# A change to a kernel

A Trainium2 kernel in raw Bass. Each change is traced through the code before it is run; then its result is given, and at the end why.

## The inputs

From the reference program:

~~~python
kernel_name = 'mk_seq_postln_d1_jaxref_r8_22b9d2'
_drawn_inputs = setup_inputs
def setup_inputs(seed: int=0):
    np.random.seed(seed)
    _w = jnp.asarray
    def _L0_attn_setup():
        import jax, jax.numpy as jnp
        import numpy as np
        B, S, E, H = (8, 128, 128, 16)
        EPS = 0.001
        key = jax.random.key(seed)
        ks = jax.random.split(key, 5)
        x = jax.random.normal(ks[0], (B, S, E), dtype=jnp.float32)
        Wq = jax.random.normal(ks[1], (E, E), dtype=jnp.float32) * 0.02
        Wk = jax.random.normal(ks[2], (E, E), dtype=jnp.float32) * 0.02
        Wv = jax.random.normal(ks[3], (E, E), dtype=jnp.float32) * 0.02
        rel_table = jax.random.normal(ks[4], (2 * S - 1, H), dtype=jnp.float32) * 0.02
        gamma = jnp.ones((E,), dtype=jnp.float32)
        beta = jnp.zeros((E,), dtype=jnp.float32)
        return {'x': x, 'Wq': Wq, 'Wk': Wk, 'Wv': Wv, 'rel_table': rel_table, 'gamma': gamma, 'beta': beta}
    _L0_attn_in = _L0_attn_setup()
    def _L0_ffn_setup():
        import jax, jax.numpy as jnp
        import numpy as np
        TOP_K = 4
        key = jax.random.key(seed)
        ks = jax.random.split(key, 5)
        B, T, D = (2, 128, 128)
        P, PD = (32, 32)
        return {'x': jax.random.normal(ks[0], (B, T, D), dtype=jnp.float32), 'hasher_w': jax.random.normal(ks[1], (PD, D), dtype=jnp.float32) * 0.03, 'keys': jax.random.normal(ks[2], (P, PD), dtype=jnp.float32) * 0.1, 'values_down': jax.random.normal(ks[3], (P, D, PD), dtype=jnp.float32) * 0.01, 'values_up': jax.random.normal(ks[4], (P, PD, D), dtype=jnp.float32) * 0.01, 'scale': jnp.full((1,), 0.1, dtype=jnp.float32)}
    _L0_ffn_in = _L0_ffn_setup()
    _d = {'L0_attn_x': _L0_attn_in['x'], 'L0_attn_Wq': _L0_attn_in['Wq'], 'L0_attn_Wk': _L0_attn_in['Wk'], 'L0_attn_Wv': _L0_attn_in['Wv'], 'L0_attn_rel_table': _L0_attn_in['rel_table'], 'L0_attn_gamma': _L0_attn_in['gamma'], 'L0_attn_beta': _L0_attn_in['beta'], 'L0_ffn_hasher_w': _L0_ffn_in['hasher_w'], 'L0_ffn_keys': _L0_ffn_in['keys'], 'L0_ffn_values_down': _L0_ffn_in['values_down'], 'L0_ffn_values_up': _L0_ffn_in['values_up'], 'L0_ffn_scale': _L0_ffn_in['scale']}
    _x0 = _d['L0_attn_x']
    _d['L0_attn_x'] = jax.random.normal(jax.random.fold_in(jax.random.key(seed), 1), (4, 512, 128), dtype=_x0.dtype)
    del _x0
    return _d
def setup_inputs(seed=0):
    import zlib
    import numpy as np
    out = dict(_drawn_inputs(seed))
    spreads = {'L0_attn_gamma': (1.0, 0.2), 'L0_attn_beta': (0.0, 0.1)}
    factors = {'L0_attn_Wq': 8.0,
     'L0_attn_Wk': 8.0,
     'L0_ffn_hasher_w': 42.005,
     'L0_ffn_keys': 41.407,
     'L0_ffn_values_down': 44.173,
     'L0_ffn_values_up': 40.714}
    for name, (base, spread) in spreads.items():
        noise = np.random.default_rng([zlib.crc32(name.encode()), seed]).standard_normal(out[name].shape)
        drawn = base * np.exp(spread * noise) if base else spread * noise
        out[name] = jnp.asarray(drawn.astype(out[name].dtype))
    for name, factor in factors.items():
        out[name] = (out[name] * factor).astype(out[name].dtype)
    return out
~~~

## The kernel

This version passes the check below. Parts that the changes do not touch are left out, as marked.

~~~python
import concourse.bass as bass
from concourse import mybir
from contextlib import ExitStack
def bass_postln_attention_product_key_ffn(nc, x, w_q, w_k, w_v, rel_table, gamma, beta,
                                          hasher_w, keys, values_down, values_up, ffn_scale, out):
    F32, BF16 = mybir.dt.float32, mybir.dt.bfloat16
    ALU, ACT, AX = mybir.AluOpType, mybir.ActivationFunctionType, mybir.AxisListType
    B, S, E = x.shape
    H = rel_table.shape[1]
    D = E // H
    P = 128
    C = S // P
    J = 4
    G = H // J
    U = G * C
    NE, PD = keys.shape
    NJ = P // PD
    FJ = NE // NJ
    TOPK = 4
    PARTS = 3
    TERMS = PARTS * PARTS * D
    SHIFT_ROW = 96
    SCORE_SCALE = float(E) ** -0.5
    LEAD = 7
    HPB = S // H
    LAST = rel_table.shape[0] - 1
    NWIN = S
    TILE = 32
    EPS_ATTENTION, EPS_LN = 1e-3, 1e-5
    def constant_from(h):
        return min(max(-(-(LAST - S + HPB + HPB * h) // HPB), 0), H)
    CG = sum(constant_from((g + 1) * J - 1) == 0 for g in range(G))
    assert B % 2 == 0 and CG == G - 2
# ... lines 34 to 36 left out
    with ctx:
        def sb(name, shape, dt=F32):
            return ctx.enter_context(nc.sbuf_tensor(name, shape, dt))
        def pb(name, shape, dt=F32):
            return ctx.enter_context(nc.psum_tensor(name, shape, dt))
        def sem(name):
            return ctx.enter_context(nc.semaphore(name))
# ... lines 44 to 46 left out
        gamma_sb, beta_sb = sb("gamma_sb", [P, E]), sb("beta_sb", [P, E])
# ... lines 48 to 54 left out
        x_sb = sb("x_sb", [P, B, C, E])
# ... lines 56 to 68 left out
        attn = sb("attn", [P, C, E])
        bias_t = sb("bias_t", [P, 2, S])
        bias_v = sb("bias_v", [P, C, H, B, D])
        z = sb("z", [P, C, E])
        stats, mv = sb("stats", [P, C, 6]), sb("mv", [P, C, 2])
        veps, rstd = sb("veps", [P, C]), sb("rstd", [P, C])
        x1, x1_t = sb("x1", [P, C, E]), sb("x1_t", [P, S])
        sim, top = sb("sim", [P, C, NE]), sb("top", [P, C, 8])
        sdiff, sexp = sb("sdiff", [P, C, NE]), sb("sexp", [P, C, NE])
# ... lines 78 to 90 left out
        stack_dram = nc.dram_tensor("stack_dram", [B, 2, H, D * PARTS * PARTS, S], BF16, kind="Internal").ap()
        rel_dram = nc.dram_tensor("rel_dram", [NWIN + P // H, H], F32, kind="Internal").ap()
        w_dram = nc.dram_tensor("w_dram", [NE, C, P], F32, kind="Internal").ap()
        waits_met = sem("waits_met")
        consts_made, stack_set = sem("consts_made"), sem("stack_set")
        x_loaded = [sem(f"x_loaded{b}") for b in range(B)]
# ... lines 97 to 107 left out
        scores_ready, probs_ready, pv_done = sem("scores_ready"), sem("probs_ready"), sem("pv_done")
        sm_ready, max_ready = sem("sm_ready"), sem("max_ready")
        shift_chain, shift_split = sem("shift_chain"), sem("shift_split")
        v_ready, o_copied, rsum_ready = sem("v_ready"), sem("o_copied"), sem("rsum_ready")
        xb_ready = sem("xb_ready")
        misc_ready, misc_done, hidden_made = sem("misc_ready"), sem("misc_done"), sem("hidden_made")
        side_ready, side_done = sem("side_ready"), sem("side_done")
        dve_step, pool_step, act_step = sem("dve_step"), sem("pool_step"), sem("act_step")
        w_loaded = [sem(f"w_loaded{j}") for j in range(FJ)]
        weighed, tail_weighed = sem("weighed"), sem("tail_weighed")
        w_written, y_made, y_stored = sem("w_written"), sem("y_made"), sem("y_stored")
        JOBS = {0: ([], ["o3"]), 2: (["shift1"], []), 4: ([], ["o0"]), 5: ([], ["x1t"]),
                6: (["sim", "shift2"], ["down0"]), 7: ([], ["down1"]), 8: ([], ["o1", "down2"]),
                9: (["shift3"], ["wt", "down3"]), 10: ([], ["down4"]), 11: (["up0"], ["down5"]),
                12: (["up1", "up2"], ["down6"]), 13: (["up3", "up4"], ["down7"]),
                14: (["shift0", "up5"], ["o2", "up6", "up7"])}
        OWN = ("shift0", "shift1", "shift2", "shift3", "o0", "o1", "o2")
        SIDE = ("o3", "o0", "x1t", "sim", "o1", f"up{FJ - 1}")
        def is_misc(n):
            return n[:2] != "up" and n not in SIDE
        def is_kept(n):
            return is_misc(n) and n[:4] != "down"
        def is_side(n):
            return n in SIDE
        def here(n, attention, experts, more):
            return (attention if n in OWN else experts) and (more or n != "shift0")
        def job(t, name, counted):
            first, every, last, tail = (
                [n for u in sorted(JOBS) for half in JOBS[u] for n in half if here(n, *kind) and (counted(n) or n == name)]
                for kind in ((True, False, True), (True, True, True), (True, True, False), (False, True, False)))
            own = 1 if counted(name) else 0
            many = [len([n for n in names if counted(n)]) for names in (first, every, last)]
            prologue = 0 if counted is is_side else 1
            if isinstance(t, int) and t == 0:
                return prologue + first.index(name) + own
            if isinstance(t, int) and t == B:
                return prologue + many[0] + (B - 2) * many[1] + many[2] + tail.index(name) + own
            names = last if isinstance(t, int) and t == B - 1 else every
            return (t - 1) * many[1] + (prologue + many[0] + names.index(name) + own)
        def shift_job(t, g, counted):
            if g:
                return job(t, f"shift{g}", counted)
            return 1 if isinstance(t, int) and t == 0 else job(t - 1, "shift0", counted)
        TAIL_VECTOR = [j for j in range(FJ) if j % 3 != 2]
        TAIL_POOL = [j for j in range(FJ) if j % 3 == 2]
        def hidden_count(f, j):
            return f * FJ + (j + 1)
        def down_bank(t, j):
            return st_ps[:, j % 3, :] if isinstance(t, int) and t == B else mi_ps[:, :]
        def score_bank(k):
            return 1 if k == U * J - 1 else k % 3
        def scores_since(k):
            return next(n for n in range(1, 5) if score_bank((k - n) % (U * J)) == score_bank(k))
        DVE_STEPS = ["astats", "amv", "bstats", "bmv", "top", "above", "ties", "n_above", "rank", "keep", "mask",
                     "wexp", "wsum", "winv", "wscale", "w", "cstats", "cmv"]
        POOL_STEPS = ["bias", "aeps", "acentre", "apow", "ascale", "gamma", "resid", "beps", "bcentre", "bpow",
                      "bscale", "sdiff", "ceps", "ccentre", "cpow"]
        ACT_STEPS = ["tanh0", "sexp"] + [f"tanh{j}" for j in range(1, FJ)]
        def dve_at(f, name):
            return f * len(DVE_STEPS) + (DVE_STEPS.index(name) + 1)
        def pool_at(f, name):
            return f * len(POOL_STEPS) + (POOL_STEPS.index(name) + 1)
        def act_at(f, name):
            return f * len(ACT_STEPS) + (ACT_STEPS.index(name) + 1)
        def prep_banks(b):
            return [(st_ps[:, 0, :], st_ps[:, 1, :], st_ps[:, 2, :]), (ov_ps[:, :], mi_ps[:, :], si_ps[:, :])][b % 2]
        def bias_banks(g):
            return [(st_ps[:, 0, :], st_ps[:, 2, :]), (st_ps[:, 1, :], st_ps[:, 0, :])][(g - CG) % 2]
        def is0(t):
            return isinstance(t, int) and t == 0
        def apart(engine):
            engine.sem_inc(waits_met, 1)
        def rounds(engine, round_):
            round_(0, True, False, True)
            with engine.Fori(1, B - 1) as t:
                round_(t, True, True, True)
            round_(B - 1, True, True, False)
            round_(B, False, True, False)
        block = ctx.enter_context(nc.Block())
        @block.sync
        def _(sp):
            def load_slice(t, g):
                if not is0(t):
                    sp.wait_ge(scores_ready, (t - 1) * (J * U) + J * C * (g + 1))
                    apart(sp)
                for a, stack in enumerate((q_stack, k_stack)):
                    src = stack_dram[t, a, g * J:(g + 1) * J]
                    sp.dma_start(stack[0:TERMS, g * J:(g + 1) * J, :], src.rearrange("h r s -> r h s")) \
                      .then_inc(stack_loaded[g], 16)
            def load_shift(t, g):
                sp.wait_ge(misc_done, shift_job(t, g, is_kept))
                sp.dma_start(q_stack[SHIFT_ROW:SHIFT_ROW + PARTS, g * J:(g + 1) * J, :]
                             .rearrange("i h (c q) -> i (h c) q", c=C), shift_rows[:, :]).then_inc(shift_loaded[g], 16)
            sp.sem_inc(y_stored, 1)
            for b in range(B):
                sp.dma_start(x_sb[:, b], x[b].rearrange("(c p) e -> p c e", p=P)).then_inc(x_loaded[b], 16)
                if b == 0:
                    for dst, src in ((wq_sb, w_q), (wk_sb, w_k), (wv_sb, w_v)):
                        sp.dma_start(dst[:], src).then_inc(proj_loaded, 16)
            sp.dma_start(beta_sb[:], bass.AP(beta.tensor, 0, [[0, P], [1, E]])).then_inc(beta_loaded, 16)
            sp.dma_start(rel_dram[0:LAST + 1, :], rel_table).then_inc(rel_written, 16)
# ... lines 209 to 215 left out
            R = J * D
            for a in range(2):
                sp.wait_ge(prep_split, 3 * a + 3)
                rows = stack_dram[0, a, 0:J].rearrange("h (d i j) s -> (h d) i j s", i=PARTS, j=PARTS)
                for n in range(PARTS):
                    dst = rows[:, :, n, :] if a == 0 else rows[:, n, :, :]
                    sp.dma_start(dst, parts[0:R, 0, a]).then_inc(first_written, 16)
            sp.wait_ge(first_written, 2 * PARTS * 16)
            sp.wait_ge(stack_set, 2)
            load_slice(0, 0)
            for b in range(B):
                for a in range(2):
# ... lines 228 to 230 left out
                    for n in range(PARTS):
                        dst = rows[:, :, n, :] if a == 0 else rows[:, n, :, :]
                        sp.dma_start(dst, parts[h0 * D:, b, a]).then_inc(parts_written[b], 16)
                if b == 0:
                    sp.wait_ge(parts_written[0], 2 * PARTS * 16)
                    for g in range(1, G):
                        load_slice(0, g)
                    sp.dma_start(gamma_sb[:], bass.AP(gamma.tensor, 0, [[0, P], [1, E]])).then_inc(rows_loaded, 16)
                    sp.dma_start(scale_sb[:], bass.AP(ffn_scale.tensor, 0, [[0, P], [1, 1]])).then_inc(rows_loaded, 16)
                if b == B - 2:
                    load_shift(0, 0)
            sp.dma_start(down_sb[:], values_down.rearrange("n d p -> d n p")).then_inc(experts_loaded, 16)
            sp.dma_start(up_sb[:], values_up.rearrange("(j n) p d -> (n p) j d", j=FJ)).then_inc(experts_loaded, 16)
            for b in range(1, B):
                sp.wait_ge(parts_written[b], 2 * PARTS * 16)
            def round_(t, attention, experts, more):
                if attention:
                    if not is0(t):
                        load_slice(t, G - 1)
                    load_shift(t, 1)
                    if more:
                        load_slice(t + 1, 0)
                    load_shift(t, 2)
                    if more:
                        load_slice(t + 1, 1)
                    load_shift(t, 3)
                if experts:
                    f = t - 1
                    sp.wait_ge(misc_done, job(t, "wt", is_kept))
                    apart(sp)
                    sp.dma_start(w_dram.rearrange("n c q -> c n q"), w_t[:, :]).then_inc(w_written, 16)
                    sp.wait_ge(w_written, f * 16 + 16)
                    for j in range(FJ):
                        src = bass.AP(w_dram.tensor, j * NJ * S, [[S, NJ], [0, PD], [1, S]])
                        sp.dma_start(w_rows[:, j, :], src).then_inc(w_loaded[j], 16)
                if attention and more:
                    load_slice(t + 1, 2)
                    load_shift(t + 1, 0)
                if experts:
                    sp.wait_ge(y_made, t)
                    apart(sp)
                    sp.dma_start(out[t - 1].rearrange("(c p) e -> p c e", p=P), y_out[:]).then_inc(y_stored, 16)
# ... lines 273 to 275 left out
        def _(pool):
            def split_shift(t, g):
                n, m = t * G + g, neg_max[:, g % 2, :]
                pool.wait_ge(max_ready, n * (J * C) + J * C)
                if not (is0(t) and g == 0):
                    pool.wait_ge(misc_ready, shift_job(t, g - 1, is_misc) if g else shift_job(t - 1, G - 1, is_misc))
                    apart(pool)
                nc.gpsimd.tensor_copy(shift_parts[:, 0, :], m).then_inc(shift_chain, 1)
                pool.wait_ge(shift_chain, n * 3 + 1)
                nc.gpsimd.tensor_sub(shift_res[:], m, shift_parts[:, 0, :]).then_inc(shift_chain, 1)
                pool.wait_ge(shift_chain, n * 3 + 2)
                apart(pool)
                nc.gpsimd.tensor_copy(shift_parts[:, 1, :], shift_res[:]).then_inc(shift_chain, 1)
                pool.wait_ge(shift_chain, n * 3 + 3)
                nc.gpsimd.tensor_sub(shift_parts[:, 2, :], shift_res[:], shift_parts[:, 1, :]).then_inc(shift_split, 1)
            def fetch_values(t, g):
                if not is0(t):
                    pool.wait_ge(pv_done, (t - 1) * U + C * (g + 1))
                    apart(pool)
                nc.gpsimd.tensor_copy(v_cur[:, :, g * J:(g + 1) * J, 0:D],
                                      v_all[:, :, g * J:(g + 1) * J, t, :]).then_inc(v_ready, 1)
            def norm(f, k, eps, dst, src, centre=True):
                pool.wait_ge(dve_step, dve_at(f, k + "mv"))
                apart(pool)
                nc.gpsimd.tensor_scalar(veps[:], mv[:, :, 1], eps, None, ALU.add).then_inc(pool_step, 1)
                if centre:
                    nc.gpsimd.tensor_tensor(dst, src, mv[:, :, 0:1].to_broadcast([P, C, E]), ALU.subtract) \
                        .then_inc(pool_step, 1)
                pool.wait_ge(pool_step, pool_at(f, k + "eps"))
                nc.gpsimd.tensor_tensor(rstd[:], veps[:], minus_half[:], ALU.pow).then_inc(pool_step, 1)
                if centre:
                    pool.wait_ge(pool_step, pool_at(f, k + "pow"))
                    return nc.gpsimd.tensor_tensor(dst, dst, rstd[:].unsqueeze(2).to_broadcast([P, C, E]), ALU.mult)
            def weigh(f, t, j):
                pool.wait_ge(hidden_made, hidden_count(f, j))
                pool.wait_ge(w_loaded[j], f * 16 + 16)
                nc.gpsimd.tensor_tensor(hid[:, j], hid[:, j], w_rows[:, j], ALU.mult).then_inc(weighed, 1)
            nc.gpsimd.memset(ident[:], 0.0).then_inc(consts_made, 1)
            pool.wait_ge(consts_made, 1)
# ... lines 315 to 331 left out
            for b in range(B):
                pool.wait_ge(prep_mm, 4 * b + 1)
                nc.gpsimd.tensor_tensor(x_sb[:, b], x_sb[:, b], beta_sb[:].unsqueeze(1).to_broadcast([P, C, E]),
                                        ALU.add).then_inc(xb_ready, 1)
            for g in range(G):
                fetch_values(0, g)
            split_shift(0, 0)
            def round_(t, attention, experts, more):
                f = t - 1
                if attention and not is0(t):
                    fetch_values(t, G - 1)
                if experts:
                    pool.wait_ge(side_done, job(t, "o3", is_side))
                    nc.gpsimd.tensor_tensor(z[:].rearrange("p c (h d) -> p c h d", d=D),
                                            attn[:].rearrange("p c (h d) -> p c h d", d=D),
                                            bias_v[:, :, :, f, :], ALU.add).then_inc(pool_step, 1)
                if attention:
                    split_shift(t, 1)
                if experts:
                    norm(f, "a", EPS_ATTENTION, z[:], z[:]).then_inc(pool_step, 1)
                    pool.wait_ge(pool_step, pool_at(f, "ascale"))
                    nc.gpsimd.tensor_tensor(z[:], z[:], gamma_sb[:].unsqueeze(1).to_broadcast([P, C, E]),
                                            ALU.mult).then_inc(pool_step, 1)
                    pool.wait_ge(pool_step, pool_at(f, "gamma"))
                    nc.gpsimd.tensor_tensor(z[:], z[:], x_sb[:, f], ALU.add).then_inc(pool_step, 1)
                    norm(f, "b", EPS_LN, x1[:], z[:]).then_inc(pool_step, 1)
                if attention:
                    if more:
                        fetch_values(t + 1, 0)
                    split_shift(t, 2)
                if experts:
                    pool.wait_ge(dve_step, dve_at(f, "top"))
                    nc.gpsimd.tensor_tensor(sdiff[:], sim[:], top[:, :, 0:1].to_broadcast([P, C, NE]),
                                            ALU.subtract).then_inc(pool_step, 1)
                if attention:
                    if more:
                        fetch_values(t + 1, 1)
                    split_shift(t, 3)
                if experts:
                    for j in range(FJ - 2) if attention else TAIL_POOL:
                        weigh(f, t, j)
                if attention and more:
                    fetch_values(t + 1, 2)
                if experts and attention:
                    weigh(f, t, FJ - 2)
                if attention and more:
                    split_shift(t + 1, 0)
                if experts and attention:
                    weigh(f, t, FJ - 1)
                    pool.wait_ge(y_stored, f * 16 + 1)
                    norm(f, "c", EPS_LN, y_out[:], y[:]).then_inc(y_made, 1)
                elif experts:
                    norm(f, "c", EPS_LN, None, None, centre=False)
            rounds(pool, round_)
        @block.scalar
        def _(act):
            def copy(dst, src, scale=1.0):
                return nc.scalar.activation(dst, src, ACT.Copy, scale=scale)
            for b in range(B):
# ... lines 391 to 405 left out
            def bias_copy(g):
# ... lines 407 to 412 left out
                copy(turned[:, 0:n, :], made)
                copy(turned[:, n:, :], made[:, n - 1:n, :].to_broadcast([P, H - n, HPB])).then_inc(bias_copied, 1)
            def bias_keep(g):
                act.wait_ge(bias_turned, g - CG + 1)
                copy(bias_v[:, :, g * J:(g + 1) * J].rearrange("p c j b d -> p c (j b d)"),
                     bias_banks(g)[1].rearrange("p (c n) -> p c n", c=C)).then_inc(bias_kept, 1)
            def bias_spread():
                act.wait_ge(bias_mm, 1)
                n = CG * J * B * D
                copy(bias_v[:, :, 0:CG * J].rearrange("p c h b d -> p c (h b d)"),
                     st_ps[:, 2, 0:n].unsqueeze(1).to_broadcast([P, C, n])).then_inc(bias_kept, 1)
            def shift_copy(t, g):
                act.wait_ge(misc_ready, shift_job(t, g, is_misc))
                if not (is0(t) and g == 0):
                    act.wait_ge(shift_loaded[(g - 1) % G], 16 * (t if g == 0 else t + 1))
                copy(shift_rows[:, :], mi_bf[0:PARTS * J * C, 0:P]).then_inc(misc_done, 1)
# ... lines 429 to 438 left out
            def exp(t, u, j):
                n = t * U + u
                act.wait_ge(scores_ready, J * n + j + 1)
                if j == 0 and not (is0(t) and u < 2):
                    act.wait_ge(pv_done, n - 1)
                nc.scalar.activation(probs[:, u % 2, j, :], st_ps[:, score_bank(u * J + j), :], ACT.Exp,
                                     scale=SCORE_SCALE).then_inc(probs_ready, 1)
            def o_copy(t, g):
                act.wait_ge(pv_done, t * U + C * (g + 1))
                if not (is0(t) and g == 0):
                    name = f"o{(g - 1) % G}"
                    act.wait_ge(*((side_ready, job(t, name, is_side)) if is_side(name) else
                                  (misc_ready, job(t, name, is_misc))))
                copy(o_sb[:], ov_ps[:]).then_inc(o_copied, 1)
# ... lines 453 to 468 left out
            def round_(t, attention, experts, more):
                def copies(half):
                    for name in half:
                        if name.startswith("shift") and here(name, attention, experts, more):
                            shift_copy(*((t, int(name[5:])) if name != "shift0" else (t + 1, 0)))
                        elif name in ("x1t", "sim", "wt") or name.startswith("down"):
                            if experts:
                                expert_copy(t, name)
                for u in range(U):
                    before, behind = JOBS.get(u, ([], []))
                    if attention:
                        for j in range(J - 1):
                            exp(t, u, j)
                    if u == 0 and experts:
                        o_copy(t - 1, G - 1)
                    if u and u % C == 0 and attention:
                        o_copy(t, u // C - 1)
                    copies(before)
                    if u == 7 and experts:
                        act.wait_ge(pool_step, pool_at(t - 1, "sdiff"))
                        nc.scalar.activation(sexp[:], sdiff[:], ACT.Exp).then_inc(act_step, 1)
                    if attention:
                        exp(t, u, J - 1)
                    copies(behind)
            rounds(act, round_)
        @block.vector
        def _(dve):
            def split(b):
                for a in range(2):
                    n = 3 * (2 * b + a)
                    hi, mid, lo = (parts[:, b, a, i, :] for i in range(PARTS))
                    dve.wait_ge(prep_copied, 4 * b + 2 + a)
                    nc.vector.tensor_sub(resid[:, a], prep_banks(b)[1 + a], hi).then_inc(prep_split, 1)
                    dve.wait_ge(prep_split, n + 1)
                    nc.vector.tensor_copy(mid, resid[:, a]).then_inc(prep_split, 1)
                    dve.wait_ge(prep_split, n + 2)
                    nc.vector.tensor_sub(lo, resid[:, a], mid).then_inc(prep_split, 1)
            for b in range(B - 1):
                split(b)
            def maximum(t, pos, c):
                n, g = t * U + pos, (pos // J) % G
                dve.wait_ge(sm_ready, C * n + c + 1)
                if pos % J == 0 and c == 0 and not (is0(t) and pos // J < 2):
                    dve.wait_ge(shift_split, t * G + pos // J - 1)
                col = (pos % J) * C + c
                nc.vector.tensor_reduce(neg_max[:, g % 2, col:col + 1], sm_ps[:, c % 2, :], AX.X, ALU.max,
                                        negate=True).then_inc(max_ready, 1)
# ... lines 516 to 520 left out
            def attend(t, g, in_round):
                name = f"o{g}"
                if is_side(name):
                    dve.wait_ge(side_ready, job(in_round, name, is_side))
                else:
                    dve.wait_ge(misc_ready, job(in_round, name, is_misc))
                bank, done = (si_ps, side_done) if is_side(name) else (mi_ps, misc_done)
                o = bank[:].rearrange("p (c j w) -> p c j w", c=C, j=J)
                n = t * G + g
                nc.vector.reciprocal(rsum[:], o[:, :, :, D]).then_inc(rsum_ready, 1)
                dve.wait_ge(rsum_ready, n + 1)
                nc.vector.tensor_tensor(attn[:, :, g * J * D:(g + 1) * J * D].rearrange("p c (j d) -> p c j d", d=D),
                                        o[:, :, :, 0:D], rsum[:].unsqueeze(3).to_broadcast([P, C, J, D]),
                                        ALU.mult).then_inc(done, 1)
            def stats_of(f, k, src):
                for c in range(C):
                    i = nc.vector.bn_stats(stats[:, c, :], src[:, c, :])
                i.then_inc(dve_step, 1)
            def mv_of(f, k):
                dve.wait_ge(dve_step, dve_at(f, k + "stats"))
                apart(dve)
                for c in range(C):
                    i = nc.vector.bn_aggr(mv[:, c, :], stats[:, c, :])
                i.then_inc(dve_step, 1)
            def after(f, name):
                dve.wait_ge(dve_step, dve_at(f, name))
            def step(i):
                i.then_inc(dve_step, 1)
            def flat(a):
                return a[:].rearrange("p c n -> p (c n)")
            def hidden(t, j):
                dve.wait_ge(act_step, act_at(t - 1, f"tanh{j}"))
                nc.vector.scalar_tensor_tensor(out=hid[:, j], in0=tanh_sb[:, j % 3, :], scalar=1.0, in1=down_bank(t, j),
                                               op0=ALU.add, op1=ALU.mult).then_inc(hidden_made, 1)
            def expert_steps(t, u, s, attention):
                f = t - 1
                at = (u, s)
                if at == (1, 0):
                    attend(f, G - 1, t)
                elif at == (1, 3):
                    dve.wait_ge(pool_step, pool_at(f, "bias"))
                    stats_of(f, "a", z)
                elif at == (2, 0):
                    mv_of(f, "a")
                elif at == (4, 1):
                    dve.wait_ge(pool_step, pool_at(f, "resid"))
                    stats_of(f, "b", z)
                elif at == (4, 2):
                    mv_of(f, "b")
                elif at == (6, 3):
                    dve.wait_ge(side_done, job(t, "sim", is_side))
                    apart(dve)
                    for c in range(C):
# ... lines 574 to 593 left out
                elif at == (8, 2):
                    after(f, "keep")
                    step(nc.vector.tensor_tensor(mask[:], keep[:], above[:], ALU.add))
                    after(f, "mask")
                    dve.wait_ge(act_step, act_at(f, "sexp"))
                    step(nc.vector.tensor_tensor(wexp[:], sexp[:], mask[:], ALU.mult))
                elif at == (8, 3):
                    after(f, "wexp")
                    step(nc.vector.tensor_reduce(wsum[:], wexp[:], AX.X, ALU.add))
                    after(f, "wsum")
                    step(nc.vector.reciprocal(winv[:], wsum[:]))
                elif at == (9, 1):
                    after(f, "winv")
                    step(nc.vector.tensor_scalar(wscale[:], winv[:], half_scale[:, 0:1], None, ALU.mult))
                    after(f, "wscale")
                    step(nc.vector.tensor_tensor(w_tok[:], wexp[:], wscale[:].unsqueeze(2).to_broadcast([P, C, NE]),
                                                 ALU.mult))
                elif at == (14, 3) and not attention:
                    for j in TAIL_VECTOR:
                        dve.wait_ge(hidden_made, hidden_count(f, j))
                        dve.wait_ge(w_loaded[j], f * 16 + 16)
                        nc.vector.tensor_tensor(hid[:, j], hid[:, j], w_rows[:, j], ALU.mult).then_inc(tail_weighed, 1)
                elif at == (15, 0):
                    dve.wait_ge(side_ready, job(t, f"up{FJ - 1}", is_side))
                    nc.vector.scalar_tensor_tensor(out=flat(y), in0=flat(x1), scalar=2.0, in1=si_ps[:],
                                                   op0=ALU.mult, op1=ALU.add).then_inc(side_done, 1)
                elif at == (15, 1):
                    dve.wait_ge(side_done, job(t, f"up{FJ - 1}", is_side))
                    stats_of(f, "c", y)
                elif at == (15, 2):
                    mv_of(f, "c")
                    if not attention:
                        dve.wait_ge(pool_step, pool_at(f, "cpow") - 1)
                        dve.wait_ge(y_stored, f * 16 + 1)
                        for c in range(C):
                            i = nc.vector.tensor_scalar(y_out[:, c, :], y[:, c, :], mv[:, c, 0:1], rstd[:, c:c + 1],
                                                        ALU.subtract, ALU.mult)
                        i.then_inc(y_made, 1)
                if s == 0 and 7 <= u < 7 + FJ:
                    hidden(t, u - 7)
            def round_(t, attention, experts, more):
                for u in range(U):
                    for s in range(C):
                        if attention and (more or u + LEAD < U):
                            maximum(t, u + LEAD, s)
                        if attention and s == 0 and u in (5, 9, 15):
                            g = {5: 0, 9: 1, 15: 2}[u]
                            attend(t, g, t)
                        if experts:
                            expert_steps(t, u, s, attention)
            rounds(dve, round_)
        @block.tensor
        def _(pe):
            mi_bf = mi_ps[:, :].bitcast(BF16)
            pitch = rel_t[:, :].ap[0][0]
            def prep(b):
                if b == 0:
                    pe.wait_ge(consts_made, 2)
                pe.wait_ge(x_loaded[b], 16)
                if b >= 2:
                    pe.wait_ge(prep_copied, 4 * (b - 2) + 4)
                    pe.wait_ge(prep_split, 3 * (2 * (b - 2) + 1) + 1)
                turned, q_made, k_made = prep_banks(b)
                for c in range(C):
                    i = nc.tensor.transpose(turned[:, c * P:(c + 1) * P], x_sb[:, b, c, :], ident[:])
                i.then_inc(prep_mm, 1)
                if b == 0:
                    pe.wait_ge(proj_loaded, 48)
                pe.wait_ge(prep_copied, 4 * b + 1)
                xt = x_t[:, b % 2, :]
                nc.tensor.matmul(q_made, wq_sb[:], xt, start=True, stop=True).then_inc(prep_mm, 1)
                nc.tensor.matmul(k_made, wk_sb[:], xt, start=True, stop=True).then_inc(prep_mm, 1)
                for c in range(C):
                    i = nc.tensor.matmul(turned[:, c * P:(c + 1) * P], xt[:, c * P:(c + 1) * P],
                                         wv_sb[:], start=True, stop=True)
                i.then_inc(prep_mm, 1)
            def maximum_scores(t, pos, c):
                n, h = t * U + pos, pos % U
                k = C * n + c
                if pos % J == 0 and c == 0:
                    pe.wait_ge(stack_loaded[pos // J % G], 32 * (t + pos // U) + 32)
                if not (is0(t) and pos == 0 and c < 2):
                    pe.wait_ge(max_ready, k - 1)
                nc.tensor.matmul(sm_ps[:, c % 2, :], q_stack[0:SHIFT_ROW, h, c * P:(c + 1) * P],
                                 k_stack[0:SHIFT_ROW, h, :], start=True, stop=True).then_inc(sm_ready, 1)
# ... lines 679 to 686 left out
            def values(t, u):
# ... lines 688 to 696 left out
                i.then_inc(pv_done, 1)
            def turn(dst, src, idn):
                return nc.tensor.transpose(dst, src, idn)
            def up(f, j, tail):
                if tail and j in TAIL_VECTOR:
                    pe.wait_ge(tail_weighed, TAIL_VECTOR.index(j) + 1)
                elif tail:
                    pe.wait_ge(weighed, f * FJ + TAIL_POOL.index(j) + 1)
                else:
                    pe.wait_ge(weighed, hidden_count(f, j))
# ... lines 707 to 711 left out
            def misc(t, name, kind):
                f = t - 1
                if name.startswith("up"):
                    j = int(name[2:])
                    if j == 0:
                        pe.wait_ge(side_done, job(t, f"up{FJ - 1}", is_side) - 1)
                    up(f, j, not kind[0])
                    return
                bank, ready = (si_ps, side_ready) if is_side(name) else (mi_ps, misc_ready)
                if is_side(name):
                    pe.wait_ge(side_done, job(t, name, is_side) - 1)
                elif not (name.startswith("down") and down_bank(t, 0) is not mi_ps and isinstance(t, int) and t == B):
                    count = job(t, name, is_kept)
                    pe.wait_ge(misc_done, count - 1 if is_kept(name) else count)
                    names = [n for u in sorted(JOBS) for half in JOBS[u] for n in half
                             if is_misc(n) and here(n, *kind)]
                    last = names[names.index(name) - 1] if names[0] != name else name
                    if last != name and last.startswith("down"):
                        pe.wait_ge(hidden_made, hidden_count(f, int(last[4:])))
                elif int(name[4:]) >= 3:
                    pe.wait_ge(hidden_made, hidden_count(f, int(name[4:]) - 3))
                if name.startswith("o"):
                    g = int(name[1:])
                    pe.wait_ge(o_copied, (f if g == G - 1 else t) * G + g + 1)
                    for c in range(C):
                        i = turn(bank[:, c * P:(c + 1) * P], o_sb[:, c * P:(c + 1) * P], ident[:])
                elif name.startswith("shift"):
                    g = int(name[5:])
                    pe.wait_ge(shift_split, (t + 1 if g == 0 else t) * G + g + 1)
                    i = turn(mi_bf[:, 0:P], shift_parts[:].rearrange("p i n -> p (i n)"), ident_bf[:])
                elif name == "x1t":
                    pe.wait_ge(pool_step, pool_at(f, "bscale"))
                    for c in range(C):
                        i = turn(bank[:, c * P:(c + 1) * P], x1[:, c, :], ident[:])
                elif name == "sim":
                    pe.wait_ge(side_done, job(t, "x1t", is_side))
                    for c in range(C):
                        i = nc.tensor.matmul(bank[:, c * NE:(c + 1) * NE], x1_t[:, c * P:(c + 1) * P], sim_w[:],
                                             start=True, stop=True)
                elif name == "wt":
                    pe.wait_ge(dve_step, dve_at(f, "w"))
                    i = turn(bank[:, 0:P], w_tok[:].rearrange("p c n -> p (c n)"), ident[:])
                else:
                    j = int(name[4:])
                    if j == 0:
                        pe.wait_ge(experts_loaded, 32)
                    i = nc.tensor.matmul(down_bank(t, j), down_sb[:, j * NJ:(j + 1) * NJ, :], x1_t[:],
                                         start=True, stop=True)
                i.then_inc(ready, 1)
            early = [(pos, c) for pos in range(LEAD) for c in range(C)]
            def early_maxima(n):
                for _ in range(n):
                    if early:
                        maximum_scores(0, *early.pop(0))
            for b in range(B):
                prep(b)
            early_maxima(3)
            pe.wait_ge(rel_loaded, 16)
            pe.wait_ge(prep_copied, 4 * (B - 1) + 4)
            pe.wait_ge(prep_split, 3 * (2 * (B - 2) + 1) + 1)
            for n in range(NWIN // P):
                i = turn(st_ps[:, 0, n * P:(n + 1) * P], rel_win[:, n, :], ident[:])
# ... lines 774 to 787 left out
            def bias_turn(g):
                pe.wait_ge(bias_copied, g - CG + 1)
                pe.wait_ge(bias_kept, g - CG + 1) if g == CG else pe.wait_ge(bias_copied, 2)
                for c in range(C):
                    i = turn(bias_banks(g)[1][:, c * P:(c + 1) * P], bias_t[:, g % 2, c * P:(c + 1) * P], ident[:])
                i.then_inc(bias_turned, 1)
# ... lines 794 to 800 left out
                        window = bass.AP(rel_t, S - 1 - HPB * h + (P // H) * kc, [[pitch, P], [HPB, n], [-1, HPB]])
                        i = nc.tensor.matmul(bias_banks(g)[0][j * TILE:(j + 1) * TILE, 0:n * HPB], v_all[:, kc, h].rearrange("p b d -> p (b d)"),
                                             window, start=(kc == 0), stop=(kc == C - 1))
                    if kc == C - 1:
                        i.then_inc(bias_mm, 1)
                    early_maxima(1)
                if g > CG:
                    bias_turn(g - 1)
            bias_turn(G - 1)
            early_maxima(J * C + 2 - (LEAD * C - len(early)))
            pe.wait_ge(prep_split, 3 * (2 * B - 2) + 1)
            pe.wait_ge(consts_made, 8)
            pe.wait_ge(shift_split, 1)
            turn(mi_bf[:, 0:P], shift_parts[:].rearrange("p i n -> p (i n)"), ident_bf[:]) \
                .then_inc(misc_ready, 1)
            early_maxima(len(early))
            pe.wait_ge(bias_kept, G - CG + 1)
            pe.wait_ge(prep_split, 3 * (2 * B - 1) + 1)
            def round_(t, attention, experts, more):
                def jobs(half):
                    for name in half:
                        if here(name, attention, experts, more) and (attention or name[:2] != "up"):
                            misc(t, name, (attention, experts, more))
                for u in range(U):
                    before, behind = JOBS.get(u, ([], []))
                    def maxima(c):
                        if attention and (more or u + LEAD < U):
                            maximum_scores(t, u + LEAD, c)
                    def score(*heads):
                        for j in heads:
                            if attention:
                                scores(t, u, j)
                    score(0)
                    maxima(0)
                    score(1, 2)
                    maxima(1)
                    if u and attention:
                        values(t, u - 1)
                    elif u == 0 and experts:
                        values(t - 1, U - 1)
                    maxima(2)
                    jobs(before)
                    score(3)
                    maxima(3)
                    jobs(behind)
                if not attention:
                    for j in range(FJ):
                        misc(t, f"up{j}", (attention, experts, more))
            rounds(pe, round_)
_INS = ["L0_attn_x", "L0_attn_Wq", "L0_attn_Wk", "L0_attn_Wv", "L0_attn_rel_table", "L0_attn_gamma", "L0_attn_beta",
        "L0_ffn_hasher_w", "L0_ffn_keys", "L0_ffn_values_down", "L0_ffn_values_up", "L0_ffn_scale"]
def kernel(**inputs):
    import numpy as np
    import concourse.bacc as bacc
    from concourse import mybir as _mybir
# ... lines 856 to 858 left out
    for name in _INS:
        a = np.ascontiguousarray(inputs[name])
        arrays[name] = a
        args.append(nc.dram_tensor(name, a.shape, _mybir.dt.from_np(a.dtype), kind="ExternalInput").ap())
    shape = arrays["L0_attn_x"].shape
    args.append(nc.dram_tensor("out", shape, _mybir.dt.float32, kind="ExternalOutput").ap())
# ... lines 865 to 867 left out
~~~

## The check

Each version is built for the chip and then run in the instruction-level simulator with its race detector on. The run must end, and the outputs must be finite and agree with the reference within bounds. A version can fail by a data race, a semaphore race, a deadlock, NaN or inf, wrong values, a read of memory that it has not written, or a refusal by the build. The simulator fills memory that was never written with NaN and refuses most reads of bytes that still belong to an earlier tile.

## Change 1, to the kernel above

~~~diff
--- before.py
+++ after.py
@@ -21,7 +21,7 @@
     TERMS = PARTS * PARTS * D
     SHIFT_ROW = 96
     SCORE_SCALE = float(E) ** -0.5
-    LEAD = 7
+    LEAD = 8
     HPB = S // H
     LAST = rel_table.shape[0] - 1
     NWIN = S
@@ -114,11 +114,17 @@
         side_ready, side_done = sem("side_ready"), sem("side_done")
         dve_step, pool_step, act_step = sem("dve_step"), sem("pool_step"), sem("act_step")
         w_loaded = [sem(f"w_loaded{j}") for j in range(FJ)]
+        tail_made = sem("tail_made")
         weighed, tail_weighed = sem("weighed"), sem("tail_weighed")
         w_written, y_made, y_stored = sem("w_written"), sem("y_made"), sem("y_stored")
+        MAXIMA = [3] * 6 + [4] * 4 + [5] * 6
+        assert sum(MAXIMA) == U * C and len(MAXIMA) == U
+        def maxima_of(u, more):
+            first = LEAD * C + sum(MAXIMA[:u])
+            return [divmod(k, C) for k in range(first, first + MAXIMA[u]) if more or k < U * C]
         JOBS = {0: ([], ["o3"]), 2: (["shift1"], []), 4: ([], ["o0"]), 5: ([], ["x1t"]),
                 6: (["sim", "shift2"], ["down0"]), 7: ([], ["down1"]), 8: ([], ["o1", "down2"]),
-                9: (["shift3"], ["wt", "down3"]), 10: ([], ["down4"]), 11: (["up0"], ["down5"]),
+                9: ([], ["wt", "down3"]), 10: (["shift3"], ["down4"]), 11: (["up0"], ["down5"]),
                 12: (["up1", "up2"], ["down6"]), 13: (["up3", "up4"], ["down7"]),
                 14: (["shift0", "up5"], ["o2", "up6", "up7"])}
         OWN = ("shift0", "shift1", "shift2", "shift3", "o0", "o1", "o2")
@@ -165,8 +171,10 @@
         ACT_STEPS = ["tanh0", "sexp"] + [f"tanh{j}" for j in range(1, FJ)]
         def dve_at(f, name):
             return f * len(DVE_STEPS) + (DVE_STEPS.index(name) + 1)
+        POOL_TAIL = ["aeps", "apow", "beps", "bpow", "sdiff", "ceps", "cpow"]
         def pool_at(f, name):
-            return f * len(POOL_STEPS) + (POOL_STEPS.index(name) + 1)
+            names = POOL_TAIL if isinstance(f, int) and f == B - 1 else POOL_STEPS
+            return f * len(POOL_STEPS) + (names.index(name) + 1)
         def act_at(f, name):
             return f * len(ACT_STEPS) + (ACT_STEPS.index(name) + 1)
         def prep_banks(b):
@@ -253,12 +261,14 @@
                     load_shift(t, 2)
                     if more:
                         load_slice(t + 1, 1)
-                    load_shift(t, 3)
                 if experts:
                     f = t - 1
                     sp.wait_ge(misc_done, job(t, "wt", is_kept))
                     apart(sp)
                     sp.dma_start(w_dram.rearrange("n c q -> c n q"), w_t[:, :]).then_inc(w_written, 16)
+                if attention:
+                    load_shift(t, 3)
+                if experts:
                     sp.wait_ge(w_written, f * 16 + 16)
                     for j in range(FJ):
                         src = bass.AP(w_dram.tensor, j * NJ * S, [[S, NJ], [0, PD], [1, S]])
@@ -340,14 +350,17 @@
                 f = t - 1
                 if attention and not is0(t):
                     fetch_values(t, G - 1)
-                if experts:
+                if experts and attention:
                     pool.wait_ge(side_done, job(t, "o3", is_side))
                     nc.gpsimd.tensor_tensor(z[:].rearrange("p c (h d) -> p c h d", d=D),
                                             attn[:].rearrange("p c (h d) -> p c h d", d=D),
                                             bias_v[:, :, :, f, :], ALU.add).then_inc(pool_step, 1)
                 if attention:
                     split_shift(t, 1)
-                if experts:
+                if experts and not attention:
+                    norm(f, "a", EPS_ATTENTION, None, None, centre=False)
+                    norm(f, "b", EPS_LN, None, None, centre=False)
+                elif experts:
                     norm(f, "a", EPS_ATTENTION, z[:], z[:]).then_inc(pool_step, 1)
                     pool.wait_ge(pool_step, pool_at(f, "ascale"))
                     nc.gpsimd.tensor_tensor(z[:], z[:], gamma_sb[:].unsqueeze(1).to_broadcast([P, C, E]),
@@ -552,11 +565,40 @@
                 dve.wait_ge(act_step, act_at(t - 1, f"tanh{j}"))
                 nc.vector.scalar_tensor_tensor(out=hid[:, j], in0=tanh_sb[:, j % 3, :], scalar=1.0, in1=down_bank(t, j),
                                                op0=ALU.add, op1=ALU.mult).then_inc(hidden_made, 1)
+            def tail_norms(f):
+                def normed(k, dst, n):
+                    dve.wait_ge(pool_step, pool_at(f, k + "pow"))
+                    for c in range(C):
+                        i = nc.vector.tensor_scalar(dst[:, c, :], z[:, c, :], mv[:, c, 0:1], rstd[:, c:c + 1],
+                                                    ALU.subtract, ALU.mult)
+                    i.then_inc(tail_made, 1)
+                    dve.wait_ge(tail_made, n)
+                dve.wait_ge(side_done, job(f + 1, "o3", is_side))
+                nc.vector.tensor_tensor(z[:].rearrange("p c (h d) -> p c h d", d=D),
+                                        attn[:].rearrange("p c (h d) -> p c h d", d=D),
+                                        bias_v[:, :, :, f, :], ALU.add).then_inc(tail_made, 1)
+                dve.wait_ge(tail_made, 1)
+                stats_of(f, "a", z)
+                dve.wait_ge(y_made, f)
+                mv_of(f, "a")
+                normed("a", z, 2)
+                nc.vector.tensor_tensor(z[:], z[:], gamma_sb[:].unsqueeze(1).to_broadcast([P, C, E]),
+                                        ALU.mult).then_inc(tail_made, 1)
+                dve.wait_ge(tail_made, 3)
+                nc.vector.tensor_tensor(z[:], z[:], x_sb[:, f], ALU.add).then_inc(tail_made, 1)
+                dve.wait_ge(tail_made, 4)
+                stats_of(f, "b", z)
+                mv_of(f, "b")
+                normed("b", x1, 5)
             def expert_steps(t, u, s, attention):
                 f = t - 1
                 at = (u, s)
                 if at == (1, 0):
                     attend(f, G - 1, t)
+                    if not attention:
+                        tail_norms(f)
+                elif at < (5, 0) and not attention:
+                    return
                 elif at == (1, 3):
                     dve.wait_ge(pool_step, pool_at(f, "bias"))
                     stats_of(f, "a", z)
@@ -608,6 +650,9 @@
                     after(f, "wscale")
                     step(nc.vector.tensor_tensor(w_tok[:], wexp[:], wscale[:].unsqueeze(2).to_broadcast([P, C, NE]),
                                                  ALU.mult))
+                    if not attention:
+                        for j in range(3):
+                            hidden(t, j)
                 elif at == (14, 3) and not attention:
                     for j in TAIL_VECTOR:
                         dve.wait_ge(hidden_made, hidden_count(f, j))
@@ -623,24 +668,27 @@
                 elif at == (15, 2):
                     mv_of(f, "c")
                     if not attention:
-                        dve.wait_ge(pool_step, pool_at(f, "cpow") - 1)
+                        dve.wait_ge(pool_step, pool_at(f, "cpow"))
                         dve.wait_ge(y_stored, f * 16 + 1)
                         for c in range(C):
                             i = nc.vector.tensor_scalar(y_out[:, c, :], y[:, c, :], mv[:, c, 0:1], rstd[:, c:c + 1],
                                                         ALU.subtract, ALU.mult)
                         i.then_inc(y_made, 1)
-                if s == 0 and 7 <= u < 7 + FJ:
+                if s == 0 and 7 <= u < 7 + FJ and (attention or u >= 10):
                     hidden(t, u - 7)
             def round_(t, attention, experts, more):
                 for u in range(U):
+                    maxima = maxima_of(u, more) if attention else []
                     for s in range(C):
-                        if attention and (more or u + LEAD < U):
-                            maximum(t, u + LEAD, s)
+                        if s < len(maxima):
+                            maximum(t, *maxima[s])
                         if attention and s == 0 and u in (5, 9, 15):
                             g = {5: 0, 9: 1, 15: 2}[u]
                             attend(t, g, t)
                         if experts:
                             expert_steps(t, u, s, attention)
+                    for pos_c in maxima[C:]:
+                        maximum(t, *pos_c)
             rounds(dve, round_)
         @block.tensor
         def _(pe):
@@ -740,7 +788,10 @@
                     pe.wait_ge(shift_split, (t + 1 if g == 0 else t) * G + g + 1)
                     i = turn(mi_bf[:, 0:P], shift_parts[:].rearrange("p i n -> p (i n)"), ident_bf[:])
                 elif name == "x1t":
-                    pe.wait_ge(pool_step, pool_at(f, "bscale"))
+                    if kind[0]:
+                        pe.wait_ge(pool_step, pool_at(f, "bscale"))
+                    else:
+                        pe.wait_ge(tail_made, 5)
                     for c in range(C):
                         i = turn(bank[:, c * P:(c + 1) * P], x1[:, c, :], ident[:])
                 elif name == "sim":
@@ -759,9 +810,9 @@
                                          start=True, stop=True)
                 i.then_inc(ready, 1)
             early = [(pos, c) for pos in range(LEAD) for c in range(C)]
-            def early_maxima(n):
+            def early_maxima(n, most=J * C + 2):
                 for _ in range(n):
-                    if early:
+                    if early and LEAD * C - len(early) < most:
                         maximum_scores(0, *early.pop(0))
             for b in range(B):
                 prep(b)
@@ -807,13 +858,13 @@
                 if g > CG:
                     bias_turn(g - 1)
             bias_turn(G - 1)
-            early_maxima(J * C + 2 - (LEAD * C - len(early)))
+            early_maxima(LEAD * C)
             pe.wait_ge(prep_split, 3 * (2 * B - 2) + 1)
             pe.wait_ge(consts_made, 8)
             pe.wait_ge(shift_split, 1)
             turn(mi_bf[:, 0:P], shift_parts[:].rearrange("p i n -> p (i n)"), ident_bf[:]) \
                 .then_inc(misc_ready, 1)
-            early_maxima(len(early))
+            early_maxima(LEAD * C, LEAD * C)
             pe.wait_ge(bias_kept, G - CG + 1)
             pe.wait_ge(prep_split, 3 * (2 * B - 1) + 1)
             def round_(t, attention, experts, more):
@@ -823,9 +874,10 @@
                             misc(t, name, (attention, experts, more))
                 for u in range(U):
                     before, behind = JOBS.get(u, ([], []))
-                    def maxima(c):
-                        if attention and (more or u + LEAD < U):
-                            maximum_scores(t, u + LEAD, c)
+                    todo = maxima_of(u, more) if attention else []
+                    def maxima(k):
+                        for pos_c in todo[k:k + 1]:
+                            maximum_scores(t, *pos_c)
                     def score(*heads):
                         for j in heads:
                             if attention:
@@ -843,6 +895,7 @@
                     score(3)
                     maxima(3)
                     jobs(behind)
+                    maxima(4)
                 if not attention:
                     for j in range(FJ):
                         misc(t, f"up{j}", (attention, experts, more))
~~~

### Trace

1. Hunks in diff order:
 - `LEAD` 7→8: early maxima, `neg_max`, `sm_ps`.
 - New semaphore `tail_made`; `MAXIMA`/`maxima_of`; `shift3` moves from u=9 to u=10 (`mi_ps`, `misc_ready`, `misc_done`).
 - `POOL_TAIL` renumbers `pool_at` for f=B-1.
 - SP: `load_shift(t, 3)` goes after the `w_dram` store.
 - Pool: tail round keeps only eps/pow for a and b.
 - DVE: `tail_norms` (z, x1, mv, stats, rstd), skipped steps, `hidden` 0..2 moved to (9,1), `cpow` without -1, new maxima loop.
 - PE: `x1t` waits `tail_made`; early maxima capped; `maxima(k)` up to index 4.

2. Sizes: B=4, S=512, C=4, J=4, G=4, U=16, FJ=8. `MAXIMA` sums to 18+16+30=64 and has 16 entries, so the assert holds. Write k=4*pos+c. Round t issues k=32..95, and the prologue issues 0..31 (LEAD*C=32). Round t ends at 95 = 64+31, and the next starts at 32 of its own numbering. PE and DVE both take their list from `maxima_of`, so `sm_ready >= C*n+c+1` and `max_ready >= k-1` advance by one in the same order. In round B-1 the filter `k < U * C` ends at 63.

3. Does an early maximum overwrite `neg_max` too soon? Buffer is g%2. pos 0..7 fill both buffers once. k=32 (pos 8, u=0) waits `shift_split >= 4t+1`, split(t,0). k=48 (u=5, index 1) waits 4t+2. k=64 (offset 32, u=9 index 2, since 30 precede u=9) waits 4t+3. k=80 (offset 48, u=12 index 4, since 44 precede) waits 4t+4. Each is the last reader of the buffer. Closed.

4. Can PE stall on a stack slice? k=64 waits `stack_loaded[0]`; SP issues `load_slice(t+1, 0)` after `load_shift(t, 1)`, whose job is at u=2. k=80 needs slice 1, issued after shift2 (u=6) and scores of u<8, before the `wt` wait. k=32 of the next round needs slice 2: SP has passed wt (u=9), shift3 (u=10), `w_written`, and scores through u=11. k=48 at u=5 needs slice 3, after `y_made`, which needs only DVE (15,2) and the pool of the round before. No wait points forward.

5. Splits in a middle round. split(t,1) needs `max_ready` 64t+32, already met on entry. split(t,2) needs 64t+48: k=47, offset 15, u=5 index 0; PE takes shift2 at u=6. split(t,3) needs 64t+64: k=63, offset 31, u=9 index 1; PE takes shift3 at u=10. split(t+1,0) needs offset 47, u=12 index 3; PE takes shift0 at u=14. Pool does `weigh` 6 first, which needs `hidden` 6 at DVE (13,0). DVE gets there through k=80, which needs split(t,3) only. Acyclic.

6. The fifth maximum: PE issues index 4 after `jobs(behind)`, DVE consumes it after step (u,3). PE index 1 of u+1 then needs all DVE steps of u. Does any DVE step in u>=10 need a PE job of u+1? `hidden` at (u,0) uses a down from u-1. (15,0) uses up7 and o2 from u=14. up7 needs `weigh` 7, from `hidden` 7 at (14,0), which needs down7 at u=13; it sits behind split(t+1,0), whose count is met at u=12. No.

7. Moving shift3 within `mi_ps`: the order becomes down2, wt, down3, shift3, down4. For wt, `last` is down2, so PE waits `hidden` 2 at (9,0). For shift3, `last` is down3, `hidden_count(f, 3)`, met at DVE (10,0), ahead of nothing PE withholds: PE index 2 needs only DVE index 0. `misc_done` count-1 for shift3 includes wt. down4 waits the count with shift3 included. ACT follows the same `JOBS`. SP waits wt then shift3, rising counts. `shift_rows` is protected by `shift_loaded[2]`. Scores u=12 can wait for shift 3 without affecting wt at u=9.

8. w_dram: its store is issued ahead of the shift 3 load, and its reads still follow `w_written >= f*16+16`, as the Trainium skill's DMA page requires for dependent DMAs. Prior reads of w_dram ended before `y_made` of the previous round. Closed.

9. Tail pool counts. f=3, base 45. Pool increments: aeps 46, apow 47, beps 48, bpow 49, sdiff 50, ceps 51, cpow 52. `POOL_TAIL` gives the same values. `norm(..., centre=False)` never touches None operands. ACT's `pool_at(t - 1, "sdiff")` has t=B as int, so it reads 50. DVE's cpow wait is 52, and dropping the -1 matches. In the Fori body f is not an int, and f=2 in round B-1 keeps the full list.

10. `tail_norms`: `side_done` for o3 is met by `attend` just before. `tail_made` goes 1 (bias add), 2 (a normed), 3 (gamma), 4 (resid), 5 (b normed); the waits 1,2,3,4,5 match. `dve_step` goes astats, amv, bstats, bmv, the same order as `DVE_STEPS`; `elif at < (5, 0) and not attention: return` removes the old four, so none is counted twice. PE's `tail_made >= 5` at u=5 needs DVE (1,0), which needs o3 at PE u=0.

11. Hazards across DVE and pool. Is mv still read by the pool's norm c of f=2 when amv writes it? `dve.wait_ge(y_made, f)` with f=3 waits for that final multiply, behind which ceps and ccentre were awaited. Is rstd overwritten? apow follows amv, hence the same wait; bpow follows bmv, hence DVE's wait for `tail_made` 2; cpow follows cmv, after 5. bmv overwrites mv only after DVE saw apow, behind which aeps ended. veps: beps follows bmv, after apow. Stats are touched only by DVE, and later DVE completions (`rsum_ready`, `tail_made` 1) are awaited before the new write.

12. New DVE reads. bias_v is written by ACT in the prologue, and PE awaits `bias_kept` before the rounds whose `sm_ready` DVE awaited. x_sb had beta added by the pool in the prologue, and gamma_sb was used by the pool in earlier rounds, whose `pool_step` DVE awaited; the wait on `rows_loaded` itself is on a left-out line. x1's old readers (x1t on PE, y on DVE) ended in round 3. z's old readers ended before bscale, which reached DVE through x1t and sim. The pointer scalars `mv[:, c, 0:1]` and `rstd[:, c:c + 1]` are both F32, all operands start at partition 0 in SBUF. The arithmetic is (z-mean)*rstd, then gamma, then x+beta: unchanged.

13. Late `hidden` 0..2 in the tail: downs 0..2 use st_ps banks 0..2 and PE does not wait for them. PE wt has `last`=down2, so it waits `hidden` 2, done at DVE (9,1) after w. DVE there needs tanh0..2 from ACT at u=6..8 and sexp at u=7, none of which needs wt. down3 waits `hidden` 0. The condition `attention or u >= 10` resumes with j=3 at u=10 through j=7 at u=14, before (14,3). Every j appears once, in order.

14. Prologue: the cap of 18 holds PE before `shift_split >= 1`, which needs `max_ready` 16. The remaining 14 come after the turn, and pos//J<2 keeps DVE from waiting. DVE's own early loop and the place of `split(B - 1)` are left out (516-520); PE's point of waiting for `prep_split` 19 is still after 18 maxima at most.

15. Weighing: no printed line gives a cycle, an unordered access or a miscount. The riskiest access is amv's write of mv while the pool may still normalise f=2, closed by `dve.wait_ge(y_made, f)`. The remaining risk is the unseen DVE prologue loop and expert_copy. The forecast is a pass.

Verdict before the run: it passes the check (chance of passing: 87 in 100).

### Result

The version passed the check.

## Why change 1 passed

A near version failed with a data race:

~~~text
RaceCondition: Single-core race (core 0)
WRITE(mv) without proper synchronization with prior op READ(mv) which is Pool instruction #168, but this WRITE is only synchronized with Pool instructions through #167.
Prior Instruction I-782 :  PL TensorScalarPtr out=[dt.float32@veps_set:[[4, 128], [1, 4]]] in=[dt.float32@mv_set+1:[[8, 128], [2, 4]], 0.00001] op0=AluOpType.add reverse0=False op1=AluOpType.bypass reverse1=False apply_transpose=False is_tensor_scalar_addr=False is_scalar_tensor_tensor=False is_tensor_tensor_scan=False negate_second_output=False  update:S[pool_step]++1
[cut]
~~~

From that version to this one:

~~~diff
--- before.py
+++ after.py
@@ -580,4 +580,5 @@
                 dve.wait_ge(tail_made, 1)
                 stats_of(f, "a", z)
+                dve.wait_ge(y_made, f)
                 mv_of(f, "a")
                 normed("a", z, 2)
~~~

The weak place is the tail round. The change moves the last batch's bias add from Pool to Vector in `tail_norms`. The earlier path waited for `pool_at(f, "bias")` before the statistics, a Pool step issued behind the previous batch's norm "c", so `mv` was safe. The middle rounds keep that wait, but the tail has no Pool bias step.

With B=4 and f=3, `dve.wait_ge(y_made, f)` takes its place. `y_made` reaches 3 only when the third batch's final multiply on Pool completes. That multiply was issued after a wait for `pool_at(f, "cpow")`, a cumulative count that includes "ceps" and "ccentre", the two readers of `mv`.

The near version differs by this one line. Its message names WRITE(mv) against a Pool read that fills `veps_set` with 0.00001 added, covered only through #167 while the read is #168. That is likely "ceps" of f=2. It stands directly behind `weigh(f, t, FJ - 1)`, the last Pool work that the tensor engine's `up7` wait passes on to Vector. The rule comes from the message: a write must be ordered after a prior read on another engine. The architecture page agrees that engines synchronize only through semaphores.

On a chip. No chip run of this version is shown, and a pass in the simulator leaves that open.

The trace in hindsight. The forecast was right. Step 11 decided it: it asks whether norm "c" of f=2 may still read `mv` when the tail writes it, and closes this with `dve.wait_ge(y_made, f)`, the very line whose absence raced in the near version. Step 12 left the `rows_loaded` wait to an unprinted line, step 13 rested its tanh order on `expert_copy`, whose body is not printed, and step 14 rested on unseen Vector prologue lines. The pass settles these for the simulator only.

To carry over. When a producer step moves from one engine to another, list every wait that followed it and check which older reads of shared scratch, here `mv`, those waits also covered; each still needs a wait that covers it.
